# A change to a kernel

A Trainium2 kernel in raw Bass for eight cores. Each change is traced through the code before it is run; then its result is given, and at the end why.

## The inputs

From the reference program:

~~~python
kernel_name = 'mk_sandwich_d1_jaxref_1024_bdba94'
def setup_inputs(seed: int = 0):
    np.random.seed(seed)
    _w = jnp.asarray
    def _L0_attn_setup():
        import jax, jax.numpy as jnp
        import numpy as np
        B, S, H = (8, 2048, 1024)
        key = jax.random.key(seed)
        k1, k2, k3 = jax.random.split(key, 3)
        x = jax.random.normal(k1, (B, S, H), dtype=jnp.float32)
        W_qkv = jax.random.normal(k2, (3 * H, H), dtype=jnp.float32) / np.sqrt(H)
        W_out = jax.random.normal(k3, (H, H), dtype=jnp.float32) / np.sqrt(H)
        return {'x': x, 'W_qkv': W_qkv, 'W_out': W_out}
    _L0_attn_in = _L0_attn_setup()
    def _L0_ffn_setup():
        import jax, jax.numpy as jnp
        import numpy as np
        NUM_EXPERTS = 8
        TOP_K = 2
        key = jax.random.key(seed)
        ks = jax.random.split(key, 4)
        B, S, H, F = (4, 4096, 1024, 4096)
        x = jax.random.normal(ks[0], (B, S, H), dtype=jnp.float32)
        router_w = jax.random.normal(ks[1], (H, NUM_EXPERTS), dtype=jnp.float32) * 0.02
        w1 = jax.random.normal(ks[2], (H, F), dtype=jnp.float32) * 0.02
        b1 = jnp.zeros((F,), dtype=jnp.float32)
        w2 = jax.random.normal(ks[3], (F, H), dtype=jnp.float32) * 0.02
        b2 = jnp.zeros((H,), dtype=jnp.float32)
        return {'x': x, 'router_w': router_w, 'w1': w1, 'b1': b1, 'w2': w2, 'b2': b2}
    _L0_ffn_in = _L0_ffn_setup()
    _d = {
        "L0_attn_x": _L0_attn_in["x"],
        "L0_attn_W_qkv": _L0_attn_in["W_qkv"],
        "L0_attn_W_out": _L0_attn_in["W_out"],
        "L0_ffn_router_w": _L0_ffn_in["router_w"],
        "L0_ffn_w1": _L0_ffn_in["w1"],
        "L0_ffn_b1": _L0_ffn_in["b1"],
        "L0_ffn_w2": _L0_ffn_in["w2"],
        "L0_ffn_b2": _L0_ffn_in["b2"],
    }
    _x0 = _d["L0_attn_x"]
    _d["L0_attn_x"] = jax.random.normal(jax.random.fold_in(jax.random.key(seed), 1), (4, 4096, 1024), dtype=_x0.dtype)
    del _x0
    return _d
~~~

## The kernel

This version passes the check below.

~~~python
import numpy as np
import ml_dtypes
import concourse.bass as bass
import concourse.mybir as mybir
from concourse.bass_utils import run_bass_kernel_spmd
F32 = mybir.dt.float32
BF16 = mybir.dt.bfloat16
AF = mybir.ActivationFunctionType
ALU = mybir.AluOpType
AX = mybir.AxisListType.X
H = 1024
HC = 8
TQ = 2048
NQT = 16
NQG = 4
TKV = 4096
NKT = 32
FF = 4096
NFC = 32
NTP = 16
ENGINES = ("sync", "gpsimd", "vector", "scalar", "tensor")
SEM_OF = {"vector": "vS", "scalar": "sS", "tensor": "tS", "gpsimd": "gS"}
RING = {"sync": ("ySy", 16), "gpsimd": ("yGp", 24)}
SEM_NAMES = (["vS", "sS", "tS", "gS"]
             + [f"ySy{i}" for i in range(16)]
             + [f"yGp{i}" for i in range(24)])
class Queues:
    def __init__(self):
        self.items = {e: [] for e in ENGINES}
        self.count = {n: 0 for n in SEM_NAMES}
        self.issued = {"sync": 0, "gpsimd": 0}
    def put(self, eng, fn, after=(), sig=True):
        name = SEM_OF[eng] if sig else None
        if sig:
            self.count[name] += 1
        self.items[eng].append((tuple(t for t in after if t), fn, name, 1))
        return (name, self.count[name]) if sig else None
    def dma(self, eng, fn, after=()):
        base, size = RING[eng]
        k = self.issued[eng]
        self.issued[eng] += 1
        name = f"{base}{k % size}"
        turn = [(name, self.count[name])] if self.count[name] else []
        self.count[name] += 16
        self.items[eng].append((tuple(t for t in after if t) + tuple(turn),
                                fn, name, 16))
        return (name, self.count[name])
    def now(self, eng):
        n = SEM_OF[eng]
        return (n, self.count[n]) if self.count[n] else None
    def emit(self, block, sems):
        for eng in ENGINES:
            def body(e, items=self.items[eng]):
                seen = {}
                for after, fn, name, inc in items:
                    for s, v in after:
                        if v > seen.get(s, 0):
                            e.wait_ge(sems[s], v)
                            seen[s] = v
                    ins = fn(e)
                    if name is not None:
                        ins.then_inc(sems[name], inc)
            getattr(block, eng)(body)
def build_program():
    nc = bass.Bass("TRN2", target_bir_lowering=False)
    def dram(name, shape, dt, kind="ExternalInput"):
        return nc.dram_tensor(name, shape, dt, kind=kind).ap()
    xo = dram("xo", [TQ, H], F32)
    xr = dram("xr", [TQ, H], F32)
    wq = dram("wq", [H, H], F32)
    wk = dram("wk", [H, H], F32)
    wv = dram("wv", [H, H], F32)
    wo = dram("wo", [H, H], F32)
    w1 = dram("w1", [H, FF], F32)
    w2 = dram("w2", [FF, H], F32)
    b1r = dram("b1r", [128, 32], F32)
    b2t = dram("b2t", [128, H], F32)
    rwr = dram("rwr", [128, 64], F32)
    idb = dram("idb", [128, 128], BF16)
    y = dram("y", [TQ, H], F32, "ExternalOutput")
    qs = dram("qs", [NQT, 128, H], BF16, "Internal")
    x2s = dram("x2s", [NQT, 128, H], F32, "Internal")
    xns = dram("xns", [TQ, H], BF16, "Internal")
    Q = Queues()
    V = lambda fn, after=(), sig=True: Q.put("vector", fn, after, sig)
    A = lambda fn, after=(), sig=True: Q.put("scalar", fn, after, sig)
    G = lambda fn, after=(), sig=True: Q.put("gpsimd", fn, after, sig)
    DS = lambda o, i, after=(): Q.dma(
        "sync", lambda e, o=o, i=i: e.dma_start(o, i), after)
    DG = lambda o, i, after=(): Q.dma(
        "gpsimd", lambda e, o=o, i=i: e.dma_start(o, i), after)
    DT = lambda o, i, after=(): Q.dma(
        "sync", lambda e, o=o, i=i: e.dma_start_transpose(o, i), after)
    def MM(o, l, m, first, last, after=(), sig=False):
        return Q.put("tensor", lambda e, o=o, l=l, m=m, f=first, s=last:
                     e.matmul(o, l, m, start=f, stop=s), after, sig)
    def TP(o, i, after=(), sig=False):
        return Q.put("tensor", lambda e, o=o, i=i:
                     e.transpose(o, i, ident[:, :]), after, sig)
    KB = 1024
    arena = nc.alloc_sbuf_tensor("arena", [128, 212800], mybir.dt.uint8)
    base = nc.sbuf_base - 212800
    def at(name, cols, dt, off):
        return nc.alloc_sbuf_tensor_at(name, [128, cols], dt,
                                       offset=base + off)
    R1, R2 = 0, 64 * KB
    T1, T2, AM, BM = 128 * KB, 144 * KB, 160 * KB, 176 * KB
    ST, QT, SM = 192 * KB, 200 * KB, 204 * KB
    xnT = at("xnT", HC * TKV, BF16, R1)
    w1b = at("w1b", HC * FF, BF16, R1)
    xn = at("xn", NKT * H, BF16, R2)
    w2b = at("w2b", NFC * H, BF16, R2)
    wqb = at("wqb", HC * H, BF16, T1)
    wkb = at("wkb", HC * H, BF16, T2)
    wvb = at("wvb", HC * H, BF16, T1)
    wob = at("wob", HC * H, BF16, T2)
    am = at("am", HC * H, BF16, AM)
    bm = at("bm", HC * H, BF16, AM)
    qst = [at(f"qst{n}", 4 * H, BF16, o)
           for n, o in enumerate((ST, BM, BM + 8 * KB))]
    pb = [at(f"pb{p}", TKV, BF16, T1 + p * 8 * KB) for p in range(2)]
    pT = [at(f"pT{p}", NKT * 128, BF16, T2 + p * 8 * KB) for p in range(2)]
    xf = [at(f"xf{p}", H, F32, BM + p * 4 * KB) for p in range(3)]
    xnb = [at(f"xnb{p}", H, BF16, BM + 12 * KB + p * 2 * KB) for p in range(2)]
    ub = [at(f"ub{p}", H, BF16, ST + p * 2 * KB) for p in range(2)]
    uT = [at(f"uT{p}", H, BF16, ST + 4 * KB + p * 2 * KB) for p in range(2)]
    qt = [at(f"qt{p}", H, BF16, QT + p * 2 * KB) for p in range(2)]
    x2T = [at(f"x2T{p}", HC * 512, BF16, T1 + p * 8 * KB) for p in range(2)]
    h1 = [at("h1a", 16 * 512, BF16, T2), at("h1b", 16 * 512, BF16, AM)]
    x2r = [at(f"x2r{p}", H, F32, BM + p * 4 * KB) for p in range(2)]
    yt = [at(f"yt{p}", H, F32, BM + 8 * KB + p * 4 * KB) for p in range(2)]
    b2b = at("b2b", H, F32, ST)
    small = [SM]
    def sm(name, cols, dt=F32):
        t = at(name, cols, dt, small[0])
        small[0] += (cols * (4 if dt is F32 else 2) + 31) // 32 * 32
        assert small[0] <= 212800
        return t
    ident = sm("ident", 128, BF16)
    eps = sm("eps", 1)
    mhalf = sm("mhalf", 1)
    b1f = sm("b1f", 32)
    rwb = sm("rwb", 64, BF16)
    st = sm("st", 4 * 12)
    mva = sm("mva", 2 * NKT)
    rsa = sm("rsa", NKT)
    nma = sm("nma", NKT)
    nmx = sm("nmx", 8)
    lsm = sm("lsm", 8)
    esm = sm("esm", 8)
    cfs = sm("cfs", 8)
    lws = sm("lws", 8)
    nmi = sm("nmi", 2)
    lsu = sm("lsu", 2)
    lin = sm("lin", 2)
    st1 = sm("st1", 2 * 12)
    st2 = sm("st2", 2 * 12)
    mv1 = sm("mv1", 2 * 2)
    mv2 = sm("mv2", 2 * 2)
    rs1 = sm("rs1", 2)
    rs2 = sm("rs2", 2)
    nm1 = sm("nm1", 2)
    nm2 = sm("nm2", 2)
    rl = sm("rl", 32)
    rmx = sm("rmx", 4)
    rex = sm("rex", 32)
    rsu = sm("rsu", 4)
    rt8 = sm("rt8", 32)
    rw4 = sm("rw4", 8)
    sc = sm("sc", 2 * 4)
    s2 = sm("s2", 2 * 4)
    ve = sm("ve", 2)
    sr = sm("sr", 2)
    pAll = nc.alloc_psum_tensor("pAll", [128, 4096], F32)
    bank = [pAll[:, b * 512:(b + 1) * 512] for b in range(8)]
    pair = [pAll[:, b * 1024:(b + 1) * 1024] for b in range(4)]
    tbank = [pAll[:, b * 512:(b + 1) * 512].bitcast(BF16) for b in range(8)]
    t_eps = V(lambda e: e.memset(eps[:, :], 1e-5))
    t_mh = V(lambda e: e.memset(mhalf[:, :], -0.5))
    t_tab = A(lambda e: e.activation(rex[:, 0:1], eps[:, 0:1], AF.Ln),
              [t_eps])
    t_q, t_k, t_x = [], [[], []], []
    def fetch_x(t, after=()):
        src = xo if t < NQT else xr
        row = (t % NQT) * 128
        t_x.append(DG(xn[:, t * H:(t + 1) * H], src[row:row + 128, :], after))
    t_id = DS(ident[:, :], idb[:, :])
    t_b1 = DS(b1f[:, :], b1r[:, :])
    def fetch_k(c, half):
        row = slice(c * 128, (c + 1) * 128)
        k = slice(half * 512, (half + 1) * 512)
        t_k[half].append(DG(wkb[:, c * H + half * 512:c * H + half * 512 + 512],
                            wk[row, k]))
    for c in range(HC):
        t_q.append(DG(wqb[:, c * H:(c + 1) * H],
                      wq[c * 128:(c + 1) * 128, :]))
        fetch_k(c, c // 4)
        if c == 3:
            for n in range(4):
                fetch_k(n, 1)
    for c in range(4, HC):
        if c == 7:
            fetch_x(1)
        fetch_k(c, 0)
        if c == 4:
            fetch_x(0)
    for t in range(2, NQT):
        fetch_x(t)
    t_xT = [None] * NKT
    def keys(t):
        return xnT[:, t * H:(t + 1) * H].rearrange("p (c k) -> p c k", c=HC)
    def keys4(t, c, n=4):
        return xnT[:, t * H:(t + n) * H].rearrange(
            "p (t c k) -> p c t k", t=n, c=HC)[:, c]
    t_ln = [None] * NKT
    t_rs = {}
    units = [[t] for t in range(12)] + [[t, t + 1] for t in range(12, NKT, 2)]
    def columns(u, buf):
        t = units[u]
        return buf[:, t[0]:t[-1] + 1]
    def moments(u):
        t = units[u]
        return mva[:, 2 * t[0]:2 * t[-1] + 2].rearrange("p (t k) -> p t k",
                                                        k=2)
    def stats_x(u):
        agg = []
        for t in units[u]:
            s = (t % 4) * 12
            xt = xn[:, t * H:(t + 1) * H]
            a = V(lambda e, s=s, xt=xt: e.bn_stats(st[:, s:s + 6],
                                                   xt[:, 0:512]), [t_x[t]])
            b = V(lambda e, s=s, xt=xt: e.bn_stats(st[:, s + 6:s + 12],
                                                   xt[:, 512:1024]))
            agg.append(V(lambda e, s=s, t=t: e.bn_aggr(
                mva[:, 2 * t:2 * t + 2], st[:, s:s + 12]), [a, b]))
        mv, r = moments(u), columns(u, rsa)
        a = A(lambda e: e.activation(r, mv[:, :, 1], AF.Ln, bias=eps[:, 0:1]),
              agg + [t_eps])
        t_rs[u] = A(lambda e: e.activation(r, r, AF.Exp, scale=-0.5), [a])
    def apply_x(u):
        mv, r, m = moments(u), columns(u, rsa), columns(u, nma)
        a = V(lambda e: e.scalar_tensor_tensor(m, mv[:, :, 0], -1.0, r,
                                               ALU.mult, ALU.mult), [t_rs[u]])
        for t in units[u]:
            xt = xn[:, t * H:(t + 1) * H]
            t_ln[t] = V(lambda e, xt=xt, t=t: e.tensor_scalar(
                xt, xt, rsa[:, t:t + 1], nma[:, t:t + 1], ALU.mult, ALU.add),
                [a])
            if t >= NTP:
                t_xT[t] = DT(keys(t), xt, [t_ln[t]])
    units_done = [0]
    applied = [0]
    def norm_apply():
        if applied[0] < units_done[0]:
            apply_x(applied[0])
            applied[0] += 1
    def norm_next():
        u = units_done[0]
        stats_x(u)
        if applied[0] < u:
            norm_apply()
        units_done[0] += 1
    free = {}
    def transpose_x(t):
        b = 6 + t % 2
        for j in range(HC):
            tok = TP(tbank[b][:, j * 128:(j + 1) * 128],
                     xn[:, t * H + j * 128:t * H + (j + 1) * 128],
                     [t_ln[t], t_id, free[b]] if j == 0 else (), j == HC - 1)
        dst = keys(t)
        src = tbank[b].rearrange("p (c t) -> p c t", c=HC)
        t_xT[t] = free[b] = A(lambda e: e.copy(dst, src), [tok])
    t_am = [[None] * HC, [None] * HC]
    part = [at(f"part{i}", 512, F32, R2 + 32 * KB + i * 2 * KB)
            for i in range(HC)]
    rest = [at(f"rest{i}", 512, F32, R2 + 48 * KB + i * 2 * KB)
            for i in range(4)]
    t_part = [None] * HC
    def am_step(i, half, c, b, first, last, aft):
        return MM(bank[b], wqb[:, c * H + i * 128:c * H + (i + 1) * 128],
                  wkb[:, c * H + half * 512:c * H + (half + 1) * 512],
                  first, last, aft, last)
    def scaled(eng, o, b, tok):
        if eng == "act":
            return A(lambda e: e.mul(o, bank[b], 0.03125), [tok])
        return V(lambda e: e.tensor_scalar(o, bank[b], 0.03125, None,
                                           ALU.mult), [tok])
    def am_cols(i, half):
        return am[:, i * H + half * 512:i * H + (half + 1) * 512]
    for c in range(4):
        for i in range(HC):
            tok = am_step(i, 0, c, i, c == 0, c == 3,
                          [t_q[c], t_k[0][c]] if i == 0 else ())
            if c == 3:
                t_part[i] = free[i] = scaled("dve" if i % 2 else "act",
                                             part[i][:, :], i, tok)
    for rows in (range(4), range(4, HC)):
        for c in range(4):
            for i in rows:
                aft = [t_k[1][c]] if i == 0 else []
                if c == 0:
                    aft.append(free[i])
                am_step(i, 1, c, i, c == 0, False, aft)
    for c in range(4, HC):
        for i in range(HC):
            tok = am_step(i, 1, c, i, False, c == HC - 1,
                          [t_q[c], t_k[1][c]] if i == 0 else ())
            if c == HC - 1:
                t_am[1][i] = free[i] = scaled("dve" if i % 2 else "act",
                                              am_cols(i, 1), i, tok)
    norm_next()
    last_bank = (0, 1, 2, 3, 4, 5, 7, 6)
    t_last = [None] * HC
    def last_step(i, c):
        aft = [t_k[0][c]] if i == 0 else []
        if c == 4:
            aft.append(free[last_bank[i]])
        t_last[i] = am_step(i, 0, c, last_bank[i], c == 4, c == HC - 1, aft)
    def last_out(i):
        b, o, p = last_bank[i], am_cols(i, 0), part[i][:, :]
        if i % 2 == 0:
            t_am[0][i] = free[b] = V(lambda e: e.scalar_tensor_tensor(
                o, bank[b], 0.03125, p, ALU.mult, ALU.add),
                [t_last[i], t_part[i]])
        else:
            r = rest[i // 2][:, :]
            free[b] = scaled("act", r, b, t_last[i])
            t_am[0][i] = G(lambda e: e.tensor_tensor(o, r, p, ALU.add),
                           [free[b], t_part[i]])
    for c in range(4, 7):
        for i in range(7):
            last_step(i, c)
    norm_apply()
    transpose_x(0)
    norm_next()
    for i in range(7):
        last_step(i, 7)
        if i == 0:
            last_out(0)
            norm_apply()
    for c in range(4, HC):
        last_step(7, c)
    t_amm = t_last[7]
    for i in (1, 6, 3, 2, 5, 4, 7):
        last_out(i)
    t_v, t_o = [], []
    for c in range(0, HC, 2):
        t_v.append(DG(
            wvb[:, c * H:(c + 2) * H].rearrange("p (c o) -> p c o", c=2),
            wv[c * 128:(c + 2) * 128, :].rearrange("(c p) o -> p c o", p=128),
            [t_amm]))
        t_o.append(DG(
            wob[:, c * H:(c + 2) * H].rearrange("p (c o) -> p c o", c=2),
            wo[c * 128:(c + 2) * 128, :].rearrange("(c p) o -> p c o", p=128),
            [t_amm]))
    for t in range(NQT, NKT):
        fetch_x(t, t_am[0] if t == NQT else ())
    t_rw = DG(rwb[:, :], rwr[:, :])
    t_qt, t_s = {}, {}
    def load_q(i):
        t_qt[i] = DS(qt[i % 2][:, :], qs[i],
                     [t_qs[i], t_s.get((i - 2, 3))])
    t_qs = [None] * NQT
    rot = [0]
    def next_free():
        b = rot[0] % 6
        rot[0] += 1
        return b
    def q_part(g, j, b, t0, n):
        for i in range(HC):
            aft = []
            if i == 0:
                aft = t_xT[4 * g + t0:4 * g + t0 + n]
                if t0 == 0:
                    aft.append(free[b])
            if g == 0 and t0 == 0 and j % 4 == 0:
                aft.append(t_am[j // 4][i])
            tok = MM(bank[b][:, t0 * 128:(t0 + n) * 128],
                     am[:, i * H + j * 128:i * H + (j + 1) * 128],
                     keys4(4 * g + t0, i, n),
                     i == 0, i == HC - 1, aft, i == HC - 1)
        return tok
    def q_out(g, j, b, tok, toks):
        o = qst[g % 3][:, :].rearrange("p (k j t) -> p k j t", k=4,
                                       j=HC)[:, :, j]
        s = bank[b].rearrange("p (k t) -> p k t", k=4)
        war = t_qs[4 * (g - 3)] if g >= 3 else None
        free[b] = A(lambda e: e.copy(o, s), [tok, war])
        toks.append(free[b])
    t_qo = []
    def store_q(g):
        d = DS(qs[4 * g:4 * g + 4].rearrange("k p f -> p k f"),
               qst[g % 3][:, :].rearrange("p (k f) -> p k f", k=4), t_qo[g])
        for k in range(4):
            t_qs[4 * g + k] = d
    t_bm = []
    def form_b(n):
        hc, half = n // 2, n % 2
        b = next_free()
        for c in range(HC):
            aft = [free[b]] if c == 0 else []
            if n == 0:
                aft += [t_v[c // 2], t_o[c // 2]]
            tok = MM(bank[b], wvb[:, c * H + hc * 128:c * H + (hc + 1) * 128],
                     wob[:, c * H + half * 512:c * H + (half + 1) * 512],
                     c == 0, c == HC - 1, aft, c == HC - 1)
        o = bm[:, hc * H + half * 512:hc * H + (half + 1) * 512]
        free[b] = A(lambda e: e.copy(o, bank[b]), [tok])
        t_bm.append(free[b])
    norm_at = {1: (0, 2, 5, 7), 3: (6,)}
    for g in range(NQG):
        toks = []
        if g == 0:
            first = [(4, 0), (5, 1), (6, 3), (7, 2), (0, 4), (1, 5)]
            for j, b in first[:2]:
                q_part(0, j, b, 0, 1)
            transpose_x(1)
            for j, b in first[2:4]:
                q_part(0, j, b, 0, 1)
            norm_next()
            norm_next()
            norm_apply()
            for j, b in first[:4]:
                q_part(0, j, b, 1, 1)
            q_part(0, 0, 4, 0, 2)
            transpose_x(2)
            q_part(0, 1, 5, 0, 2)
            transpose_x(3)
            norm_next()
            for j, b in first:
                q_part(0, j, b, 2, 1)
            norm_next()
            done = []
            for n, (j, b) in enumerate(first):
                done.append((j, b, q_part(0, j, b, 3, 1)))
                if n == 1:
                    q_out(0, *done[0], toks)
                    q_out(0, *done[1], toks)
                    norm_next()
                    transpose_x(4)
            norm_next()
            transpose_x(5)
            for d in done[2:4]:
                q_out(0, *d, toks)
            done.append((2, 0, q_part(0, 2, 0, 0, 4)))
            transpose_x(6)
            norm_next()
            q_part(0, 3, 1, 0, 2)
            transpose_x(7)
            done.append((3, 1, q_part(0, 3, 1, 2, 2)))
            for d in done[4:]:
                q_out(0, *d, toks)
            norm_next()
            rot[0] = 2
        if g == 2:
            norm_apply()
        for j in range(HC if g else 0):
            if j in norm_at.get(g, ()):
                norm_next()
            b = next_free()
            q_out(g, j, b, q_part(g, j, b, 0, 4), toks)
            if g < 3 and j in (0, 2, 4, 6):
                transpose_x(4 * (g + 1) + j // 2)
        t_qo.append(toks)
        if g == 0:
            store_q(0)
        if g == 1:
            load_q(0)
            load_q(1)
    rot[0] = 2
    for n in range(16):
        if n in (1, 3, 6, 8, 11, 13, 15):
            norm_next()
        form_b(n)
    norm_apply()
    t_bmm = Q.now("tensor")
    for g in (3, 1, 2):
        store_q(g)
    t_xf = {}
    t_exp, t_cf, t_resc, t_pT = {}, {}, {}, {}
    t_rows = []
    t_ctx, t_ub, t_uT, t_out = {}, {}, {}, {}
    t_x2, t_x2s, t_xnb, t_xns = {}, {}, {}, {}
    t_rstd = {}
    pair_free = {p: [free[2 * p], free[2 * p + 1]] for p in range(4)}
    out_free = []
    def load_x(i):
        t_xf[i] = DG(xf[i % 3][:, :], xo[i * 128:(i + 1) * 128, :],
                     [t_x2s.get(i - 3), t_xnb.get(i - 3), t_qs[4], t_qs[8]])
    def scores(i, c, pr=None):
        p = i % 2
        wide = i == NQT - 1 and c == 2
        if pr is None:
            pr = 3 if wide else c % 2
        aft = [t_qt[i]] + (out_free if wide else pair_free[pr])
        if i == 0:
            aft = aft + t_xT[8 * c:8 * c + 8]
        for j in range(HC):
            for hf in range(2):
                k = c * 1024 + hf * 512
                tok = MM(bank[2 * pr + hf], qt[p][:, j * 128:(j + 1) * 128],
                         keys4(k // 128, j),
                         j == 0, j == HC - 1,
                         aft if j == 0 and hf == 0 else (),
                         j == HC - 1 and hf == 1)
        t_s[(i, c)] = tok
        n = nmx[:, p * 4 + c:p * 4 + c + 1]
        mx = V(lambda e: e.tensor_reduce(n, pair[pr], AX, ALU.max,
                                         negate=True),
               [tok, t_cf.get(i - 2)])
        o = pb[p][:, c * 1024:(c + 1) * 1024]
        l = lsm[:, p * 4 + c:p * 4 + c + 1]
        t_exp[(i, c)] = A(
            lambda e: e.activation(o, pair[pr], AF.Exp, bias=n, accum_out=l),
            [mx, t_bmm, t_cf.get(i - 2), t_pT.get(i - 2)])
        pair_free[pr] = [t_exp[(i, c)]]
        if wide:
            out_free[:] = [t_exp[(i, c)]]
    def softmax_tail(i):
        p = i % 2
        sl = slice(p * 4, p * 4 + 4)
        nm_, l_, e_, c_, w_ = (x[:, sl] for x in (nmx, lsm, esm, cfs, lws))
        mi, su, li = (x[:, p:p + 1] for x in (nmi, lsu, lin))
        a = V(lambda e: e.tensor_reduce(mi, nm_, AX, ALU.min),
              [t_exp[(i, 3)]])
        a = A(lambda e: e.activation(e_, nm_, AF.Exp, bias=mi, scale=-1.0),
              [a])
        a = V(lambda e: e.tensor_tensor(w_, e_, l_, ALU.mult), [a])
        a = V(lambda e: e.reduce_sum(su, w_, axis=AX), [a])
        a = V(lambda e: e.reciprocal(li, su), [a])
        t_cf[i] = V(lambda e: e.tensor_scalar(c_, e_, li, None, ALU.mult),
                    [a])
    def rescale(i):
        p = i % 2
        t_resc[i] = []
        for c in range(4):
            o = pb[p][:, c * 1024:(c + 1) * 1024]
            t_resc[i].append(V(lambda e, o=o, c=c: e.tensor_scalar(
                o, o, cfs[:, p * 4 + c:p * 4 + c + 1], None, ALU.mult),
                [t_cf[i]]))
    def transpose_p(i):
        p = i % 2
        t_pT[i] = DT(pT[p][:, :].rearrange("p (b q) -> p b q", q=128),
                     pb[p][:, :], t_resc[i] + [t_ctx.get(i - 2), t_bmm])
    def context(i):
        p = i % 2
        for kb in range(NKT):
            for hf in range(2):
                aft = []
                if hf == 0 and kb == 0:
                    aft = [t_pT[i], t_ub.get(i - 1)]
                    if i == 0:
                        aft += pair_free[2]
                tok = MM(bank[4 + hf], pT[p][:, kb * 128:(kb + 1) * 128],
                         xn[:, kb * H + hf * 512:kb * H + (hf + 1) * 512],
                         kb == 0, kb == NKT - 1, aft,
                         hf == 1 and (kb == NKT - 1 or
                                      i == NQT - 1 and kb % 4 == 3))
                if i == NQT - 1 and hf == 1 and kb % 4 == 3:
                    t_rows.append(tok)
        t_ctx[i] = tok
    def copy_u(i):
        o = ub[i % 2][:, :]
        t_ub[i] = A(lambda e: e.copy(o, pair[2]),
                    [t_ctx[i], t_uT.get(i - 2), t_qs[NQT - 1]])
    def transpose_u(i):
        p = i % 2
        t_uT[i] = DT(uT[p][:, :].rearrange("p (b q) -> p b q", q=128),
                     ub[p][:, :], [t_ub[i], t_out.get(i - 2)])
    def out_proj(i):
        p = i % 2
        for j in range(HC):
            for hf in range(2):
                aft = []
                if j == 0 and hf == 0:
                    aft = [t_uT[i]] + out_free
                    if i == 0:
                        aft += t_bm
                tok = MM(bank[6 + hf], uT[p][:, j * 128:(j + 1) * 128],
                         bm[:, j * H + hf * 512:j * H + (hf + 1) * 512],
                         j == 0, j == HC - 1, aft, j == HC - 1 and hf == 1)
        t_out[i] = tok
    def rstd_gp(i, mv, r, after):
        p = i % 2
        a = V(lambda e: e.tensor_scalar(ve[:, p:p + 1],
                                        mv[:, 2 * p + 1:2 * p + 2], 1e-5,
                                        None, ALU.add), after)
        return G(lambda e: e.tensor_tensor(r, ve[:, p:p + 1], mhalf[:, :],
                                           ALU.pow), [a, t_mh])
    def norm_small(i, src, stt, mv, rs, nm, after):
        p = i % 2
        s = p * 12
        a = V(lambda e: e.bn_stats(stt[:, s:s + 6], src[:, 0:512]), after)
        b = V(lambda e: e.bn_stats(stt[:, s + 6:s + 12], src[:, 512:1024]))
        a = V(lambda e: e.bn_aggr(mv[:, 2 * p:2 * p + 2], stt[:, s:s + 12]),
              [a, b])
        r = rs[:, p:p + 1]
        if i >= NQT - 3:
            a = rstd_gp(i, mv, r, [a])
        else:
            a = A(lambda e: e.activation(r, mv[:, 2 * p + 1:2 * p + 2], AF.Ln,
                                         bias=eps[:, 0:1]), [a])
            a = A(lambda e: e.activation(r, r, AF.Exp, scale=-0.5), [a])
        return V(lambda e: e.scalar_tensor_tensor(
            nm[:, p:p + 1], mv[:, 2 * p:2 * p + 1], -1.0, r,
            ALU.mult, ALU.mult), [a])
    def finish_a(i):
        p = i % 2
        x = xf[i % 3][:, :]
        a = norm_small(i, pair[3], st1, mv1, rs1, nm1, [t_out[i]])
        if i >= NQT - 3:
            a = V(lambda e: e.tensor_scalar(x, x, nm1[:, p:p + 1], None,
                                            ALU.add), [a, t_xf[i]])
        else:
            a = A(lambda e: e.activation(x, x, AF.Identity,
                                         bias=nm1[:, p:p + 1]),
                  [a, t_xf[i]])
        t_x2[i] = V(lambda e: e.scalar_tensor_tensor(
            x, pair[3], rs1[:, p:p + 1], x, ALU.mult, ALU.add), [a])
        out_free[:] = [t_x2[i]]
        t_x2s[i] = DG(x2s[i], x, [t_x2[i]])
    def finish_b(i):
        p = i % 2
        x = xf[i % 3][:, :]
        o = xnb[p][:, :]
        a = norm_small(i, x, st2, mv2, rs2, nm2, [t_x2[i]])
        if i >= NQT - 3:
            t_xnb[i] = V(lambda e: e.tensor_scalar(
                o, x, rs2[:, p:p + 1], nm2[:, p:p + 1], ALU.mult, ALU.add),
                [a, t_xns.get(i - 2)])
        else:
            t_xnb[i] = A(lambda e: e.activation(
                o, x, AF.Identity, bias=nm2[:, p:p + 1],
                scale=rs2[:, p:p + 1]), [a, t_xns.get(i - 2)])
        t_xns[i] = DG(xns[i * 128:(i + 1) * 128, :], o, [t_xnb[i]])
    t_x2T, t_w1, t_w2, t_f1 = {}, [], [], {}
    def load_x2T(g):
        war = [t_pT[NQT - 2 + g]] + t_w2[5:6] if g < 2 else [t_f1[(g - 2, NFC - 1)]]
        t_x2T[g] = DT(x2T[g % 2][:, :].rearrange("p (c t) -> p c t", t=512),
                      xns[g * 512:(g + 1) * 512, :],
                      [t_xns[4 * g + k] for k in range(4)] + war)
    def load_w1(n, after):
        t_w1.append(DG(
            w1b[:, n * 4096:(n + 1) * 4096].rearrange(
                "p (c f) -> p c f", c=HC),
            w1[:, n * 512:(n + 1) * 512].rearrange("(c p) f -> p c f", p=128),
            [t_s[(NQT - 1, n // 2)], after]))
    def load_w2():
        for n in range(8):
            t_w2.append(DG(
                w2b[:, n * 4 * H:(n + 1) * 4 * H].rearrange(
                    "p (c o) -> p c o", c=4),
                w2[n * 512:(n + 1) * 512, :].rearrange("(c p) o -> p c o",
                                                       p=128),
                [t_rows[n]]))
    load_x(0)
    load_x(1)
    scores(0, 0, 0)
    scores(0, 1, 1)
    scores(0, 2, 3)
    scores(1, 0, 2)
    scores(0, 3, 0)
    load_q(2)
    load_x(2)
    softmax_tail(0)
    rescale(0)
    transpose_p(0)
    scores(1, 1, 1)
    scores(1, 2, 3)
    scores(1, 3, 2)
    out_free[:] = pair_free[3]
    softmax_tail(1)
    rescale(1)
    scores(2, 0)
    scores(2, 1)
    context(0)
    transpose_p(1)
    for i in range(1, NQT - 3):
        copy_u(i - 1)
        transpose_u(i - 1)
        if i > 1:
            scores(i + 1, 0)
            scores(i + 1, 1)
        scores(i + 1, 2)
        if i == 1:
            scores(i + 1, 3)
        out_proj(i - 1)
        finish_a(i - 1)
        if i > 1:
            scores(i + 1, 3)
        load_q(i + 2)
        finish_b(i - 1)
        load_x(i + 2)
        softmax_tail(i + 1)
        rescale(i + 1)
        context(i)
        transpose_p(i + 1)
    t_h1, t_f2, t_y, t_ys, t_x2r, t_s2 = ({} for _ in range(6))
    f_free = {}
    o_free = {}
    t_b2 = None
    slot = [0]
    def next_bank():
        b = slot[0] % 4
        slot[0] += 1
        return b
    def ffn1(g, fc):
        b = next_bank()
        aft = [f_free[b], t_w1[fc // 4], t_x2T[g]]
        for j in range(HC):
            f = fc // 4 * 4096 + j * 512 + fc % 4 * 128
            tok = MM(bank[b], w1b[:, f:f + 128],
                     x2T[g % 2][:, j * 512:(j + 1) * 512],
                     j == 0, j == HC - 1, aft if j == 0 else (), j == HC - 1)
        t_f1[(g, fc)] = tok
        return lambda: gelu(g, fc, b, tok)
    def gelu(g, fc, b, tok):
        o = h1[fc // 16][:, (fc % 16) * 512:(fc % 16 + 1) * 512]
        war = []
        if g == 0:
            war = [t_ctx[NQT - 2] if fc < 8 else t_ctx[NQT - 1]
                   if fc < 16 else t_out[NQT - 1]]
        f_free[b] = t_h1[(g, fc)] = A(
            lambda e: e.activation(o, bank[b], AF.Gelu_apprx_tanh,
                                   bias=b1f[:, fc:fc + 1]),
            [tok, t_b1] + war)
    def router(g):
        q = g % 2
        b = next_bank()
        for k in range(4):
            for j in range(HC):
                tok = MM(bank[b][:, k * 8:(k + 1) * 8],
                         x2T[q][:, j * 512 + k * 128:j * 512 + (k + 1) * 128],
                         rwb[:, j * 8:(j + 1) * 8], j == 0, j == HC - 1,
                         [f_free[b], t_rw] if k == 0 and j == 0 else (),
                         k == 3 and j == HC - 1)
        v4 = lambda x: x.rearrange("p (t k) -> p t k", k=8)
        wide = lambda x: x.unsqueeze(2).to_broadcast([128, 4, 8])
        lg, ex = v4(rl[:, :]), v4(rex[:, :])
        a = V(lambda e: e.tensor_reduce(rmx[:, :], v4(bank[b][:, 0:32]), AX,
                                        ALU.max), [tok, t_s2.get(g - 1)])
        a = V(lambda e: e.tensor_tensor(lg, v4(bank[b][:, 0:32]),
                                        wide(rmx[:, :]), ALU.subtract), [a])
        f_free[b] = a
        a = A(lambda e: e.activation(rex[:, :], rl[:, :], AF.Exp),
              [a, t_tab])
        a = V(lambda e: e.tensor_reduce(rsu[:, :], ex, AX, ALU.add), [a])
        a = V(lambda e: e.reciprocal(rsu[:, :], rsu[:, :]), [a])
        a = V(lambda e: e.tensor_tensor(lg, ex, wide(rsu[:, :]), ALU.mult),
              [a])
        tops = []
        for k in range(4):
            tops.append(V(lambda e, k=k: e.max(rt8[:, k * 8:(k + 1) * 8],
                                               rl[:, k * 8:(k + 1) * 8]), [a]))
        t8 = v4(rt8[:, :])
        a = V(lambda e: e.tensor_tensor(rsu[:, :], t8[:, :, 0], t8[:, :, 1],
                                        ALU.add), tops)
        a = V(lambda e: e.reciprocal(rsu[:, :], rsu[:, :]), [a])
        a0 = V(lambda e: e.tensor_tensor(rw4[:, 0:4], t8[:, :, 0], rsu[:, :],
                                         ALU.mult), [a])
        a1 = V(lambda e: e.tensor_tensor(rw4[:, 4:8], t8[:, :, 1], rsu[:, :],
                                         ALU.mult), [a])
        s = sc[:, q * 4:(q + 1) * 4]
        z = s2[:, q * 4:(q + 1) * 4]
        a = V(lambda e: e.tensor_tensor(s, rw4[:, 0:4], rw4[:, 4:8], ALU.add),
              [a0, a1])
        t_s2[g] = V(lambda e: e.tensor_tensor(z, s, s, ALU.mult), [a])
    def ffn2_part(g, k, pr, fc, hf):
        aft = [t_h1[(g, fc)]]
        if g == 0:
            aft.append(t_w2[fc // 4])
        if fc == 0:
            aft.append(o_free.get(pr))
            if pr < 2:
                aft += [f_free[2 * pr], f_free[2 * pr + 1]]
        l = h1[fc // 16][:, (fc % 16) * 512 + k * 128:
                         (fc % 16) * 512 + (k + 1) * 128]
        return MM(bank[2 * pr + hf], l,
                  w2b[:, fc * H + hf * 512:fc * H + (hf + 1) * 512],
                  fc == 0, fc == NFC - 1, aft, fc == NFC - 1)
    def ffn2(g, ks, fcs=range(NFC)):
        for fc in fcs:
            for k in ks:
                pr = pair_of(g, k)
                for hf in range(2):
                    t_f2[(4 * g + k, hf)] = ffn2_part(g, k, pr, fc, hf)
    def pair_of(g, k):
        return k if g == 0 else 2 + k % 2
    def ffn2_last(cuts, banks):
        pieces = []
        for c0, c1, b in zip(cuts[:-1], cuts[1:], banks):
            o = bank[b][:, 0:c1 - c0]
            for fc in range(NFC):
                f = (fc % 16) * 512 + 384
                tok = MM(o, h1[fc // 16][:, f:f + 128],
                         w2b[:, fc * H + c0:fc * H + c1],
                         fc == 0, fc == NFC - 1,
                         [t_h1[(3, fc)], o_free[b // 2]], fc == NFC - 1)
            pieces.append((slice(c0, c1), o, tok))
        return pieces
    def load_x2r(t):
        war = [t_y.get(t - 2)]
        if t < 2:
            war += [t_x2s[13 + x] for x in range(3)] + [t_xnb[15]]
        t_x2r[t] = DG(x2r[t % 2][:, :], x2s[t], war + [t_x2s[t]])
    def finish_y(g, k, pr, pieces=None):
        t = 4 * g + k
        p = t % 2
        x, o = x2r[p], yt[p]
        sd, s, w = st1, p * 12, 512
        if pieces:
            sd, s, w = st, 0, 256
        parts = pieces or [(slice(0, 1024), pair[pr], t_f2[(t, 1)])]
        war = [t_x2s[15], t_xns[15], t_xns[14]] if t < 2 else t_ys[t - 2]
        st_done = []
        for c, acc, done in parts:
            a = V(lambda e, c=c, acc=acc: e.tensor_tensor(
                o[:, c], acc, b2b[:, c], ALU.add), [done, t_b2] + war)
            for h in range(c.start // w, c.stop // w):
                st_done.append(V(lambda e, h=h: e.bn_stats(
                    sd[:, s + 6 * h:s + 6 * h + 6],
                    o[:, h * w:(h + 1) * w]), [a]))
        o_free[pr] = a
        if pr < 2:
            f_free[2 * pr] = f_free[2 * pr + 1] = a
        a = V(lambda e: e.bn_aggr(mv1[:, 2 * p:2 * p + 2],
                                  sd[:, s:s + 6 * H // w]), st_done)
        a0 = a
        mean, var = mv1[:, 2 * p:2 * p + 1], mv1[:, 2 * p + 1:2 * p + 2]
        q = (g % 2) * 4 + k
        v_, r_, n_ = (x_[:, p:p + 1] for x_ in (ve, sr, nm1))
        a = V(lambda e: e.tensor_scalar(v_, var, s2[:, q:q + 1], 1e-5,
                                        ALU.mult, ALU.add), [a, t_s2[g]])
        a = G(lambda e: e.tensor_tensor(rs1[:, p:p + 1], v_, mhalf[:, :],
                                        ALU.pow), [a, t_mh])
        centred = []
        if pieces:
            centred = [V(lambda e, c=c: e.tensor_scalar(
                o[:, c], o[:, c], mean, None, ALU.subtract), [a0])
                for c in (slice(0, 512), slice(512, 1024))]
        a = V(lambda e: e.tensor_scalar(r_, rs1[:, p:p + 1], sc[:, q:q + 1],
                                        None, ALU.mult), [a])
        if not centred:
            t_n = V(lambda e: e.scalar_tensor_tensor(
                n_, mean, -1.0, r_, ALU.mult, ALU.mult), [a])
            a = A(lambda e: e.activation(x[:, :], x[:, :], AF.Identity,
                                         bias=n_), [t_n, t_x2r[t]])
        t_ys[t] = []
        for c, acc, done in parts:
            t_y[t] = V(lambda e, c=c: e.scalar_tensor_tensor(
                o[:, c], o[:, c], r_, x[:, c], ALU.mult, ALU.add),
                [a, t_x2r[t]] + centred)
            t_ys[t].append(DS(y[t * 128:(t + 1) * 128, c], o[:, c],
                              [t_y[t]]))
    e = NQT - 1
    copy_u(e - 3)
    transpose_u(e - 3)
    load_q(e)
    for c in range(4):
        scores(e - 1, c)
    softmax_tail(e - 1)
    rescale(e - 1)
    transpose_p(e - 1)
    load_x2T(0)
    for c in range(4):
        scores(e, c)
    f_free = {b: t_exp[(e, 3)] for b in range(4)}
    softmax_tail(e)
    rescale(e)
    context(e - 2)
    copy_u(e - 2)
    transpose_u(e - 2)
    transpose_p(e)
    for n in range(2):
        load_w1(n, t_pT[e - 1])
    out_proj(e - 3)
    finish_a(e - 3)
    finish_b(e - 3)
    for n in range(2, 8):
        load_w1(n, t_pT[e])
    context(e - 1)
    copy_u(e - 1)
    transpose_u(e - 1)
    out_proj(e - 2)
    finish_a(e - 2)
    finish_b(e - 2)
    load_x(e)
    for fc in range(6):
        ffn1(0, fc)()
    context(NQT - 1)
    load_w2()
    copy_u(NQT - 1)
    transpose_u(NQT - 1)
    out_proj(NQT - 2)
    finish_a(NQT - 2)
    finish_b(NQT - 2)
    for fc in range(6, 16):
        ffn1(0, fc)()
    held = [ffn1(0, fc) for fc in (16, 17, 18)]
    out_proj(NQT - 1)
    for h in held:
        h()
    finish_a(NQT - 1)
    finish_b(NQT - 1)
    t_b2 = DS(b2b[:, :], b2t[:, :], [t_out[NQT - 1], t_uT[NQT - 1]])
    o_free = {2: t_ub[NQT - 1], 3: t_x2[NQT - 1]}
    for g in range(4):
        if g + 1 < 4:
            load_x2T(g + 1)
        when = 29 if g == 0 else 22
        for fc in range(19 if g == 0 else 0, when):
            ffn1(g, fc)()
            if g == 1 and fc in (3, 7):
                finish_y(0, 2 + fc // 4, 2 + fc // 4)
        router(g)
        for fc in range(when, NFC):
            ffn1(g, fc)()
        load_x2r(4 * g)
        load_x2r(4 * g + 1)
        if g == 0:
            ffn2(0, (2, 3, 0, 1), range(24))
            for k in range(4):
                ffn2(0, (k,), range(24, NFC))
            for k in range(2):
                finish_y(0, k, k)
                load_x2r(k + 2)
            continue
        for k in range(4):
            pr = pair_of(g, k)
            if g == 3 and k == 3:
                finish_y(g, k, pr, ffn2_last((0, 512, 768, 1024), (6, 7, 4)))
            else:
                ffn2(g, (k,))
                finish_y(g, k, pr)
            if k < 2:
                load_x2r(4 * g + k + 2)
    ends = [(n, v) for n, v in Q.count.items() if n[0] == "y" and v]
    Q.put("sync", lambda e: e.nop(), ends, sig=False)
    sems = {n: nc.alloc_semaphore(n) for n in SEM_NAMES}
    with nc.Block("init") as b0:
        for n, eng in enumerate(ENGINES):
            def clear(e, own=SEM_NAMES[n::len(ENGINES)]):
                for s in own:
                    e.sem_clear(sems[s])
            getattr(b0, eng)(clear)
    with nc.Block() as block:
        Q.emit(block, sems)
    return nc
def _prep_inputs(L0_attn_x, L0_attn_W_qkv, L0_attn_W_out, L0_ffn_router_w,
                 L0_ffn_w1, L0_ffn_b1, L0_ffn_w2, L0_ffn_b2):
    f32 = np.float32
    x = np.ascontiguousarray(np.asarray(L0_attn_x, dtype=f32))
    Wqkv = np.asarray(L0_attn_W_qkv, dtype=f32)
    Wout = np.asarray(L0_attn_W_out, dtype=f32)
    rw = np.asarray(L0_ffn_router_w, dtype=f32)
    w1 = np.ascontiguousarray(np.asarray(L0_ffn_w1, dtype=f32))
    w2 = np.ascontiguousarray(np.asarray(L0_ffn_w2, dtype=f32))
    b1 = np.asarray(L0_ffn_b1, dtype=f32)
    b2 = np.asarray(L0_ffn_b2, dtype=f32)
    wq_ = np.ascontiguousarray(Wqkv[0::3, :])
    wk_ = np.ascontiguousarray(Wqkv[1::3, :])
    wv_ = np.ascontiguousarray(Wqkv[2::3, :])
    wo_ = np.ascontiguousarray(Wout.T)
    b1r = np.ascontiguousarray(b1.reshape(32, 128).T)
    b2t = np.ascontiguousarray(np.broadcast_to(b2, (128, H)))
    rwr = np.ascontiguousarray(rw.reshape(8, 128, 8).transpose(1, 0, 2)
                               .reshape(128, 64))
    idb = np.eye(128, dtype=ml_dtypes.bfloat16)
    shared = dict(wq=wq_, wk=wk_, wv=wv_, wo=wo_, w1=w1, w2=w2,
                  b1r=b1r, b2t=b2t, rwr=rwr, idb=idb)
    in_maps = []
    for c in range(8):
        b, h = c // 2, c % 2
        m = dict(shared)
        m["xo"] = np.ascontiguousarray(x[b, h * TQ:(h + 1) * TQ, :])
        m["xr"] = np.ascontiguousarray(x[b, (1 - h) * TQ:(2 - h) * TQ, :])
        in_maps.append(m)
    return in_maps
def kernel(L0_attn_x, L0_attn_W_qkv, L0_attn_W_out, L0_ffn_router_w,
           L0_ffn_w1, L0_ffn_b1, L0_ffn_w2, L0_ffn_b2):
    in_maps = _prep_inputs(L0_attn_x, L0_attn_W_qkv, L0_attn_W_out,
                           L0_ffn_router_w, L0_ffn_w1, L0_ffn_b1,
                           L0_ffn_w2, L0_ffn_b2)
    nc = build_program()
    res = run_bass_kernel_spmd(nc, in_maps, core_ids=list(range(8)))
    out = np.empty((4, 4096, 1024), dtype=np.float32)
    for c in range(8):
        b, h = c // 2, c % 2
        out[b, h * TQ:(h + 1) * TQ, :] = res.results[c]["y"]
    return out
~~~

## The check

Each version is built for the chip and then run in the instruction-level simulator with its race detector on. The run must end, and the outputs must be finite and agree with the reference within bounds. A version can fail by a data race, a semaphore race, a deadlock, NaN or inf, wrong values, a read of memory that it has not written, or a refusal by the build. The simulator fills memory that was never written with NaN and refuses most reads of bytes that still belong to an earlier tile.

## Change 1, to the kernel above

~~~diff
--- before.py
+++ after.py
@@ -261,20 +261,28 @@
             norm_apply()
         units_done[0] += 1
     free = {}
-    def transpose_x(t):
+    t_half = {}
+    def transpose_x(t, halves=False):
         b = 6 + t % 2
         for j in range(HC):
             tok = TP(tbank[b][:, j * 128:(j + 1) * 128],
                      xn[:, t * H + j * 128:t * H + (j + 1) * 128],
-                     [t_ln[t], t_id, free[b]] if j == 0 else (), j == HC - 1)
+                     [t_ln[t], t_id, free[b]] if j == 0 else (),
+                     j == HC - 1)
         dst = keys(t)
         src = tbank[b].rearrange("p (c t) -> p c t", c=HC)
-        t_xT[t] = free[b] = A(lambda e: e.copy(dst, src), [tok])
+        if halves:
+            t_half[t] = A(lambda e: e.copy(dst[:, 0:4], src[:, 0:4]),
+                          [tok])
+            t_xT[t] = free[b] = A(lambda e: e.copy(dst[:, 4:8], src[:, 4:8]),
+                                  [tok])
+        else:
+            t_xT[t] = free[b] = A(lambda e: e.copy(dst, src), [tok])
     t_am = [[None] * HC, [None] * HC]
     part = [at(f"part{i}", 512, F32, R2 + 32 * KB + i * 2 * KB)
             for i in range(HC)]
     rest = [at(f"rest{i}", 512, F32, R2 + 48 * KB + i * 2 * KB)
-            for i in range(4)]
+            for i in range(5)]
     t_part = [None] * HC
     def am_step(i, half, c, b, first, last, aft):
         return MM(bank[b], wqb[:, c * H + i * 128:c * H + (i + 1) * 128],
@@ -318,12 +326,12 @@
         t_last[i] = am_step(i, 0, c, last_bank[i], c == 4, c == HC - 1, aft)
     def last_out(i):
         b, o, p = last_bank[i], am_cols(i, 0), part[i][:, :]
-        if i % 2 == 0:
+        if i in (0, 2, 6):
             t_am[0][i] = free[b] = V(lambda e: e.scalar_tensor_tensor(
                 o, bank[b], 0.03125, p, ALU.mult, ALU.add),
                 [t_last[i], t_part[i]])
         else:
-            r = rest[i // 2][:, :]
+            r = rest[i // 2 if i % 2 else 4][:, :]
             free[b] = scaled("act", r, b, t_last[i])
             t_am[0][i] = G(lambda e: e.tensor_tensor(o, r, p, ALU.add),
                            [free[b], t_part[i]])
@@ -369,10 +377,13 @@
     def q_part(g, j, b, t0, n):
         for i in range(HC):
             aft = []
+            rows = range(4 * g + t0, 4 * g + t0 + n)
             if i == 0:
-                aft = t_xT[4 * g + t0:4 * g + t0 + n]
+                aft = [t_half.get(t, t_xT[t]) for t in rows]
                 if t0 == 0:
                     aft.append(free[b])
+            elif i == 4:
+                aft = [t_xT[t] for t in rows if t in t_half]
             if g == 0 and t0 == 0 and j % 4 == 0:
                 aft.append(t_am[j // 4][i])
             tok = MM(bank[b][:, t0 * 128:(t0 + n) * 128],
@@ -414,7 +425,7 @@
             first = [(4, 0), (5, 1), (6, 3), (7, 2), (0, 4), (1, 5)]
             for j, b in first[:2]:
                 q_part(0, j, b, 0, 1)
-            transpose_x(1)
+            transpose_x(1, True)
             for j, b in first[2:4]:
                 q_part(0, j, b, 0, 1)
             norm_next()
@@ -446,7 +457,7 @@
             transpose_x(6)
             norm_next()
             q_part(0, 3, 1, 0, 2)
-            transpose_x(7)
+            transpose_x(7, True)
             done.append((3, 1, q_part(0, 3, 1, 2, 2)))
             for d in done[4:]:
                 q_out(0, *d, toks)
~~~

### Trace

1. The diff, hunk by hunk.
- Hunk 1: `transpose_x` gains `halves`. The ScalarE copy out of `tbank[b]` becomes two copies (chunks 0:4 and 4:8), both waiting on `tok`. New dict `t_half`. `rest` grows from 4 to 5 tiles. Touches banks 6/7, `xnT`, `sS`, arena bytes at R2+56 KB.
- Hunk 2: `last_out(4)` moves from VectorE to ScalarE plus GpSimd through `rest[4]`. Touches bank 4, `part[4]`, `am_cols(4, 0)`, `vS`, `sS`, `gS`.
- Hunk 3: `q_part` waits on `t_half` at `i == 0` and on `t_xT` at `i == 4`. Touches `xnT` reads.
- Hunks 4 and 5: tiles 1 and 7 use `halves=True`, both with b = 7.

2. The signal of the transposes. `sig` is still `j == HC - 1`, so `tS` counts are unchanged. Both half copies wait on the eighth transpose. The Trainium skill, page "TensorE: Matmul & The Clock Gate", states that matmuls complete in program order, so no transpose still writes bank 7 when the first half copy starts.

3. Shapes. `tbank[7]` is [128, 1024] bf16, so `src` is [128, 8, 128] and `src[:, 0:4]` is elements 0..511. `keys(1)` covers `xnT` columns 1024..2047; the halves write 1024..1535 and 1536..2047. For tile 7 they write 7168..7679 and 7680..8191. The ranges are disjoint and together cover the tile. A bf16 PSUM read and an SBUF write are legal on ScalarE. Each lambda binds its own call's `dst` and `src`.

4. Release of bank 7. `free[7]` is the second copy's token. Does it cover the first copy's read? `sS` rises by one per signalling ScalarE instruction. With `t_half[1]` = n, `t_xT[1]` = n+1, the value n+1 needs both increments, given that the queue is strict FIFO as the Trainium skill's page "PSUM — Partial Sum Buffer" states. The next writers of bank 7 are `transpose_x(3)` and, after tile 7, `transpose_x(9)` (g = 1, j = 2); both wait on `free[b]` at `j == 0`. The two copies run on one engine, so there is no two-engine bank pair.

5. Readers of tile 1 in `q_part`. Matmul `i` reads `keys4(4 * g + t0, i, n)`, chunk i only.
- `q_part(0, j, b, 0, 1)`: rows = {0}, no `t_half`, waits on `t_xT[0]` as before; at `i == 4` the list is empty.
- `q_part(0, 4, 0, 1, 1)`: rows = {1}; i = 0..3 follow the wait on `t_half[1]`, and i = 4..7 follow the wait on `t_xT[1]`.
- `q_part(0, 0, 4, 0, 2)`: rows = {0, 1}, the same two waits, already met.
- `q_part(0, 2, 0, 0, 4)`: rows 0..3, tokens `t_xT[0]`, `t_half[1]`, `t_xT[2]`, `t_xT[3]`.

Each wait is emitted on the tensor queue ahead of the matmul that needs it. The append of `t_am[j // 4][i]` still comes after the new `elif`, so it survives at `i == 4`.

6. Readers of tile 7. `q_part(0, 3, 1, 2, 2)` reads rows 2 and 3 only. The first reader is g = 1, j = 0: rows 4..7, with `t_half[7]` at i = 0 and `t_xT[7]` at i = 4. Groups 2 and 3 hold no halved tile. `scores(0, 0)` waits on `t_xT[0:8]`, the full tokens. No read of chunks 4..7 precedes its writer.

7. Placement of `rest[4]`. Bytes R2+56 KB to R2+58 KB, inside `xn`, which has 2 KB per tile: `part` overlays tiles 16..23, `rest[0..3]` tiles 24..27, and `rest[4]` tile 28. It lies below T1 at 128 KB, and no allocation total grows. The index map gives i = 1, 3, 5, 7 → 0, 1, 2, 3 and i = 4 → 4, so no two share a tile. ScalarE writes all 512 fp32 columns under the name `rest4`, and the GpSimd add reads them after `free[b]`.

8. Reuse of those bytes by `fetch_x(28)`. Can the DMA overwrite `rest[4]` before the add has read it? The line is `fetch_x(t, t_am[0] if t == NQT else ())`. At t = 16 the GpSimd queue waits on all eight `t_am[0]` tokens, which are filled by then because the `last_out` loop runs earlier. Entry 4 is now a `gS` token. The G adds are issued in the order 1, 3, 5, 4, 7, giving `gS` = 1..5, so `t_am[0][4]` = 4 and `t_am[0][7]` = 5. The waits in list order are `vS`, `gS` ≥ 1, `vS`, `gS` ≥ 2, ≥ 4, (3 skipped as seen), `vS`, ≥ 5. The value 5 needs all five completions. `fetch_x(17..31)` are issued behind those waits on the same queue, so tile 28 is written after the read.

9. Bank 4 in `last_out(4)`. `last_bank[4]` = 4. `scaled("act", ...)` waits on `t_last[4]`, the `stop` matmul at c = 7, which signals through `last`. ScalarE is now the only reader. The next writer is `q_part(0, 0, 4, 0, 2)` with t0 = 0, which waits on `free[4]`, the ScalarE token. VectorE meanwhile reads banks 0, 2 and 7 (i = 6), not bank 4.

10. The GpSimd add. Its operands `r`, `p` and `o` are all in SBUF, so there is no PSUM operand. `part[4]` was written by ScalarE and is awaited through `t_part[4]`. The value is 0.03125·bank + part in fp32, rounded once to bf16, the same sum as on VectorE. It writes `am` columns 4096..4607; neighbours i = 5 and i = 7 write other columns and read other `rest` tiles, so no GpSimd instruction reads another's output. The first reader of half 0 is j = 0, `q_part(0, 0, 4, 0, 2)`, where `j % 4 == 0` adds `t_am[0][4]` at i = 4. Calls with j = 1, 2, 3 follow on the tensor queue.

11. Waits lost from VectorE. The removed instruction waited on `t_last[4]` and `t_part[4]`. The next VectorE work is `stats_x`, which waits on `t_x[t]`, and `apply_x`, which waits on `t_rs`; neither touches bank 4 or `part[4]`. The later write of `bm` over `am` comes from `form_b` copies after tensor tokens that follow the wait on `t_am[0][4]`.

12. Deadlock and semaphores. Every new token is created in program order before it is used, and each queue is emitted in that order, so no cycle can form. Counts come from `Queues.put` and adjust themselves. The DMA ring indices are unchanged.

13. Weighing. No step found a fault. The riskiest new access is `rest[4]` overlaying `xn` tile 28, closed by `fetch_x(t, t_am[0] if t == NQT else ())`. Next is the read of chunks 4..7 of tiles 1 and 7, closed by `elif i == 4: aft = [t_xT[t] for t in rows if t in t_half]`. The version is expected to pass.

Verdict before the run: it passes the check (chance of passing: 92 in 100).

### Result

The version passed the check. It also gave the right result on a Trainium2 chip.

## Why change 1 passed

A near version failed with a data race:

~~~text
PsumBankConflict: PSUM bank conflict (core 0): Activation READ(pAll) and the earlier PE WRITE(pAll) both use PSUM bank 7, partitions 0-31, and nothing orders them: the earlier instruction is PE instruction #160 and engine Activation is only synchronized with PE instructions through #156.
Prior Instruction I-3563 :  PE Matmult out=[dt.bfloat16@pAll_set+8064:[[8192, 128], [1, 128]]] in=[dt.bfloat16@ident_80_set:[[128, 128], [1, 128]], dt.bfloat16@xn_45_set+1920:[[32768, 128], [1, 128]]] start_tensor_calc=True stop_tensor_calc=True is_transpose=True tile_size=(128, 128) tile_position=(0, 0)  update:S[tS]++1
[cut]
~~~

From that version to this one:

~~~diff
--- before.py
+++ after.py
@@ -265,16 +265,14 @@
     def transpose_x(t, halves=False):
         b = 6 + t % 2
-        toks = []
         for j in range(HC):
             tok = TP(tbank[b][:, j * 128:(j + 1) * 128],
                      xn[:, t * H + j * 128:t * H + (j + 1) * 128],
                      [t_ln[t], t_id, free[b]] if j == 0 else (),
-                     j == HC - 1 or halves and j == 3)
-            toks.append(tok)
+                     j == HC - 1)
         dst = keys(t)
         src = tbank[b].rearrange("p (c t) -> p c t", c=HC)
         if halves:
             t_half[t] = A(lambda e: e.copy(dst[:, 0:4], src[:, 0:4]),
-                          [toks[3]])
+                          [tok])
             t_xT[t] = free[b] = A(lambda e: e.copy(dst[:, 4:8], src[:, 4:8]),
                                   [tok])
~~~

The most fragile place is the split evacuation of `tbank[7]` in `transpose_x(t, halves=True)`. The eight transposes of a tile all write one PSUM bank, and the two half copies read disjoint columns of it. The deciding rule is in the Trainium skill, page "PSUM — Partial Sum Buffer": two engines on one bank and quadrant collide even at different addresses. The message applies the same rule.

The passing version gives both copies `[tok]`, the token of the last transpose (`j == HC - 1`), so TensorE has finished with the bank before ScalarE reads.

The near version signalled also at `j == 3` and let the first copy wait on `[toks[3]]`. The message shows the result: the ScalarE read is synchronized only through PE instruction #156, while #160 writes bank 7, four transposes later. I-3563 reads `xn` at offset 1920 = 1024 + 7·128, so tile 1, chunk 7, and writes at 8064 = 7·1024 + 896. The reader is likely the `dst[:, 0:4]` copy, whose columns 0..511 do not overlap 896..1023; sharing the bank suffices.

On the consumer side, `elif i == 4` waits on `t_xT[t]` before chunks 4..7 are read. `fetch_x(t, t_am[0] if t == NQT else ())` protects `rest[4]`.

The trace in hindsight. Step 2 decided it: both half copies wait on the eighth transpose, so bank 7 has no TensorE writer during the first copy. The near version's conflict confirms that this wait is needed. Step 13 ranked `rest[4]` and the chunk reads as riskiest and left out the bank guard, the place where the near version broke.

Step 6 stands in "The first reader is g = 1, j = 0: rows 4..7": no earlier call reads tile 7, since every g = 0 call reads rows 0..3. The `gS` values of step 8 (order 1, 3, 5, 4, 7) recount correctly. Its list of waits is false in one place: `last_out(6)` is queued on VectorE before `last_out(2)`, so the `vS` value of i = 6 is below the one already awaited for i = 2, and `emit` skips that last `vS` wait too. The order stays safe, because the wait for i = 2 covers i = 6.

To carry over. When a PSUM evacuation is split so that consumers can start early, and TensorE's later writes to the same bank and quadrant do not wait for the earlier piece's copy, check that every piece waits on the last TensorE write to that bank and quadrant, not only on the writes to its own columns. Then check that each consumer waits on the piece that holds the chunk it reads.
